# A change to a kernel

A Trainium2 kernel in Tile. Each change is traced through the code before it is run; then its result is given, and at the end why.

## The inputs

From the reference program:

~~~python
kernel_name = 'mk_xattn_ffn_d4_seqx_r4_756ab0'
~~~

The reference program's inputs, by name, type and shape:

~~~text
x: float32 [16, 256, 256]
ctx_2048: float32 [16, 256, 512]
itok_Bx1_68_817: int32 [16, 1]
mask_BxS2_if0: int32 [16, 256]
mask_BxS2_ik0: int32 [16, 256]
mask_BxS2_fk1: float32 [16, 256]
L0_xattn_b: float32 [256]
L0_ffn_router_w: float32 [256, 8]
L0_ffn_w1: float32 [8, 256, 1024]
L0_ffn_w2: float32 [8, 1024, 256]
L0_ffn_bias: float32 [1, 1, 256]
L1_xattn_W_in: float32 [256, 256]
L1_xattn_b_in: float32 [256]
L1_xattn_g_res: float32 [256]
L1_xattn_g_init: float32 [512]
L1_ffn_gate_w: float32 [8, 256]
L1_ffn_w_gate: float32 [8, 256, 352]
L1_ffn_w_up: float32 [8, 256, 352]
L1_ffn_w_down: float32 [8, 352, 256]
L1_ffn_sw_gate: float32 [256, 352]
L1_ffn_sw_up: float32 [256, 352]
L1_ffn_sw_down: float32 [352, 256]
L1_ffn_shared_gate_w: float32 [1, 256]
L2_xattn_b: float32 [1]
L2_ffn_n1_w: float32 [256]
L2_ffn_n2_w: float32 [256]
L2_ffn_wq: float32 [256, 256]
L2_ffn_wk: float32 [256, 256]
L2_ffn_wv: float32 [256, 256]
L2_ffn_wo: float32 [256, 256]
L2_ffn_qn_w: float32 [16]
L2_ffn_kn_w: float32 [16]
L2_ffn_gate_w: float32 [4, 256]
L2_ffn_e0_up: float32 [512, 256]
L2_ffn_e0_down: float32 [256, 512]
L2_ffn_e1_w1: float32 [512, 256]
L2_ffn_e1_w2: float32 [512, 256]
L2_ffn_e1_down: float32 [256, 512]
L2_ffn_e2_l1: float32 [512, 256]
L2_ffn_e2_l2: float32 [512, 512]
L2_ffn_e2_l3: float32 [512, 512]
L2_ffn_e2_l4: float32 [256, 512]
L2_ffn_e3_down: float32 [256, 256]
L2_ffn_e3_up: float32 [512, 256]
L2_ffn_e3_out: float32 [256, 512]
L3_xattn_W_src: float32 [512, 512]
L3_xattn_b_src: float32 [512]
L3_xattn_W_tgt: float32 [256, 256]
L3_xattn_b_tgt: float32 [256]
L3_xattn_W_out: float32 [256, 512]
L3_xattn_b_out: float32 [256]
L3_ffn_weight: float32 [256, 256]
L3_ffn_bias: float32 [256]
~~~

## The kernel

This version passes the check below. Parts that the changes do not touch are left out, as marked.

~~~python
import math
from contextlib import ExitStack
import concourse.bass as bass
import concourse.tile as tile
from concourse import mybir, bass_isa
from concourse.masks import make_identity
from concourse._compat import with_exitstack
F32 = mybir.dt.float32
BF16 = mybir.dt.bfloat16
I32 = mybir.dt.int32
U32 = mybir.dt.uint32
AF = mybir.ActivationFunctionType
ALU = mybir.AluOpType
AX = mybir.AxisListType
PSUM = bass.MemoryType.PSUM
DRAM = bass.MemoryType.DRAM
P = 128
B, S, D = 16, 256, 256
NT = B * 2
# ... lines 20 to 25 stand in the diff
@with_exitstack
def tile_kernel(ctx: ExitStack, tc: tile.TileContext, a, out):
    nc = tc.nc
    V, A, G, T = nc.vector, nc.scalar, nc.gpsimd, nc.tensor
    dma = nc.sync.dma_start
    const = ctx.enter_context(tc.tile_pool(name="const", bufs=1))
    aw = ctx.enter_context(tc.tile_pool(name="aw", bufs=2))
    sm = ctx.enter_context(tc.tile_pool(name="sm", bufs=4))
    ps = {}
    def psums(stack, name, mm, tr, acc):
        for k, n in (("mm", mm), ("tr", tr), ("acc", acc)):
            ps[k] = stack.enter_context(tc.tile_pool(name=f"{name}_{k}", bufs=n, space=PSUM))
    def pmm():
        return ps["mm"].tile([P, 512], F32, name="pmm", tag="pmm")
    def ptr():
        return ps["tr"].tile([P, 512], F32, name="ptr", tag="ptr")
    def pacc():
        return ps["acc"].tile([P, 512], F32, name="pacc", tag="pacc")
    def ct(shape, name, dt=F32):
        return const.tile(shape, dt, name=name, tag=name)
    def small(n, name, dt=F32, bufs=4):
        return sm.tile([P, n], dt, name=name, tag=name, bufs=bufs)
    ident = ct([P, P], "ident")
# ... lines 49 to 51 left out
    ones_bf = ct([P, P], "ones_bf", BF16)
# ... lines 53 to 58 left out
    for c in range(2):
        for j in range(4):
            for k in range(3):
                G.affine_select(
                    selw[:, c, :], selw[:, c, :], [[0, P]], ALU.not_equal, 1.0,
                    base=-(32 * j + 2 * k + c), channel_multiplier=1,
# ... lines 65 to 68 left out
    iota = ct([P, 256], "iota")
    G.iota(iota, [[1, 256]], base=0, channel_multiplier=0, allow_small_or_imprecise_dtypes=True)
    desc = ct([P, 8], "desc")
    G.iota(desc, [[-1, 8]], base=8, channel_multiplier=0, allow_small_or_imprecise_dtypes=True)
    def row_bc(ap, n, name, pool=const):
        t = pool.tile([P, n], F32, name=name, tag=name)
        dma(t, ap.unsqueeze(0).to_broadcast([P, n]))
        return t
    def col(ap, c, name, pool=const):
        t = pool.tile([P, c], F32, name=name, tag=name)
# ... lines 79 to 84 stand in the diff
        turn[0] ^= 1
        if turn[0] if on is None else on is V:
            if scale is None:
                V.tensor_copy(dst, src)
            else:
                V.tensor_scalar(dst, src, scale, None, ALU.mult)
        else:
            if scale is None:
                A.copy(dst, src)
            else:
                A.activation(dst, src, AF.Copy, scale=scale)
    def rsqrt(dst, src, mul, add, n):
        t = small(n, f"rsq{n}")
        G.tensor_scalar(t, src, mul, add, ALU.mult, ALU.add)
        G.tensor_tensor(dst, t, neghalf[:, :n], ALU.pow)
    def ln_stats(b, premul=1.0):
        mv = sm.tile([P, 2, 2], F32, name="mv", tag="mv")
# ... lines 102 to 108 left out
    def normed(dst, b, t, mv, r, split=None):
        src = xs[b][:, t, :]
        if split:
            src = src.rearrange("p (h d) -> p h d", d=split)
        V.tensor_scalar(dst, src, mv[:, t, 0:1], r[:, t : t + 1], ALU.subtract, ALU.mult)
# ... lines 114 to 120 left out
    def transposed(dst, src, scale=None, on=None):
        p = ptr().rearrange("p (c t) -> p c t", c=2)
        for c in range(2):
            for t in range(2):
                T.transpose(p[:, c, t * P : (t + 1) * P], src[:, t, c * P : (c + 1) * P], ident)
        if scale is None:
            evac(dst, p, on=on)
        else:
            for c in range(2):
                evac(dst[:, c, :], p[:, c, :], scale[:, c : c + 1])
# ... lines 131 to 134 left out
            return pool.tile([P, 512], F32, name="big", tag="big", bufs=bufs)
        return tile_
    def score_max(cp, t, QT, KT, n, put, mask=None, causal=False):
# ... lines 138 to 142 left out
        for i in range(2):
            c = 2 * cp + i
            for j in range(4):
                rows = slice(32 * j, 32 * j + n)
# ... lines 147 to 152 left out
    def probs(cp, kc, QT, KT, n, bias, scale, minus=None, mask=None, causal=False):
# ... lines 154 to 158 left out
        for i in range(2):
            c = 2 * cp + i
            if minus is not None:
                for j in range(4):
                    rows = slice(32 * j, 32 * j + 32)
                    T.matmul(sc[j][:, i, :], lhsT=sel[rows, i, :], rhs=minus[rows, :], start=True, stop=False)
            for j in range(4):
                rows = slice(32 * j, 32 * j + n)
# ... lines 167 to 184 left out
    def heads_transposed(dst, src, h0, on=None):
# ... lines 186 to 188 left out
        evac(dst, p, on=on)
# ... lines 190 to 258 left out
    def top2(pr, n, E, ohs, ms):
        cand = sm.tile([P, n, E], F32, name=f"cand{n}", tag=f"cand{n}", bufs=2)
        cm = small(n, f"cm{n}", bufs=2)
        dbc = desc[:, 8 - E :].unsqueeze(1).to_broadcast([P, n, E])
        for k in range(2):
            V.tensor_reduce(ms[k], pr, AX.X, ALU.max)
            V.tensor_tensor(cand, pr, ms[k].unsqueeze(2).to_broadcast([P, n, E]), ALU.is_equal)
            V.tensor_tensor(cand, cand, dbc, ALU.mult)
            V.tensor_reduce(cm, cand, AX.X, ALU.max)
            V.tensor_tensor(ohs[k], cand, cm.unsqueeze(2).to_broadcast([P, n, E]), ALU.is_equal)
            if k == 0:
                V.tensor_scalar(cand, ohs[0], -2.0, None, ALU.mult)
                V.tensor_tensor(pr, pr, cand, ALU.add)
    def at_work(b):
        return 0 <= b < B
    def do(f, b, *more):
        if at_work(b):
            f(b, *more)
# ... lines 277 to 280 left out
    with ExitStack() as l01:
        c01 = l01.enter_context(tc.tile_pool(name="c01", bufs=1))
        dram = l01.enter_context(tc.tile_pool(name="dram", bufs=1, space=DRAM))
        xe = [dram.tile([8 * CAP, D], F32, name=f"xe{k}", tag=f"xe{k}") for k in range(2)]
        ye = [dram.tile([8 * CAP + 1, D], F32, name=f"ye{k}", tag=f"ye{k}") for k in range(2)]
        def t01(shape, name, dt=F32):
            return c01.tile(shape, dt, name=name, tag=name)
        idx4 = [t01([P, 8, 2], f"idx{g}", U32) for g in range(B // 4)]
        wk4 = [t01([P, 2, 8], f"wk{g}") for g in range(B // 4)]
        def idx(b, t, k):
            return idx4[b // 4][:, 2 * (b % 4) + t, k : k + 1]
# ... lines 292 to 298 stand in the diff
            ring[0] = rings(at[0], 10)
            psums(l0, "ps0", 6, 1, 1)
            l0.enter_context(tc.manual_schedule(engines={mybir.EngineType.PE}))
            bk = c0.tile([B, S], F32, name="bk")
            dma(bk, a["L0_b"].unsqueeze(0).to_broadcast([B, S]))
            lens_i = c0.tile([B, 1], I32, name="lens_i")
            dma(lens_i, a["itok"])
            lens = c0.tile([B, 1], F32, name="lens")
            V.tensor_copy(lens, lens_i)
            bias = c0.tile([B, S], F32, name="bias")
            V.tensor_scalar(bias, iota[:B], lens, -1.0e12, ALU.is_ge, ALU.mult)
            V.tensor_tensor(bias, bias, bk, ALU.add)
            biasd = dram.tile([B, S], F32, name="biasd", tag="biasd")
# ... lines 312 to 322 stand in the diff
            V.memset(zero, 0.0)
            for k in range(2):
                for i in range(4):
                    dma(xe[k][i * 1024 : (i + 1) * 1024, :].rearrange("(p r) d -> p (r d)", p=P), zero)
                dma(ye[k][8 * CAP :, :], zero[0:1, :D])
            qpads = []
            for i in range(4):
                q = c0.tile([P, 16, 32], F32, name=f"qpad{i}")
                V.memset(q, 0.0)
                V.memset(q[:, :, 16], 1.0)
                qpads.append(q)
            kpads, vpads = [], []
            for i in range(3):
                k = c0.tile([P, 4, S], F32, name=f"kpad{i}")
                V.memset(k, 1.0)
                kpads.append(k)
# ... lines 339 to 344 stand in the diff
            def prepare(b):
                dma(xs[b], a["x"][b].rearrange("(t p) d -> p t d", p=P))
                val = load_v(b)
                KT = KTs[b] = kpads[b % 3]
                for j in range(4):
                    dma(
                        KT[32 * j : 32 * j + 16, :, :],
                        a["ctxT"][b, :D, :].rearrange("(c j i) k -> j i c k", j=4, i=16)[j],
                    )
                    dma(KT[32 * j + 16 : 32 * j + 17, :, :], biasd[b : b + 1, :].unsqueeze(1).to_broadcast([1, 4, S]))
                va = vas[b] = vpads[b % 3]
                G.tensor_copy(va[:, :, :, :16], val.rearrange("p k (h d) -> p k h d", d=16))
                mv, r = ln_stats(b, 16.0)
# ... lines 358 to 380 left out
            def back(b, t):
                p = ptr()
                for c in range(4):
                    T.transpose(p[:, c * P : (c + 1) * P], oTs[b][:, c, t * P : (t + 1) * P], ident)
                o = at[0].tile([P, D], F32, name="o", tag="o", bufs=3)
                normalized(t, p.rearrange("p (h d) -> p h d", d=32), o.rearrange("p (h d) -> p h d", d=16))
                G.tensor_tensor(xs[b][:, t, :], xs[b][:, t, :], o, ALU.add)
                if t == 1:
                    mv, r = ln_stats(b)
# ... lines 390 to 395 stand in the diff
            def router(b):
                g = b // 4
                if b % 4 == 0:
                    lgs[g] = sm.tile([P, 8, 8], F32, name="lg0", tag="lg0", bufs=2)
                p = ptr()
# ... lines 401 to 407 left out
                if b % 4 == 3:
                    pr = sm.tile([P, 8, 8], F32, name="pr0", tag="pr0", bufs=2)
# ... lines 410 to 412 left out
            def slots(g):
                oh = lgs.pop(g)
# ... lines 415 to 423 left out
                pos = sm.tile([P, 16, 8], F32, name="pos", tag="pos", bufs=2)
# ... lines 425 to 427 left out
                slot = small(16, "slot", bufs=2)
# ... lines 429 to 432 left out
                first = small(16, "first", bufs=2)
# ... lines 434 to 437 left out
                for b in range(4 * g, 4 * g + 4):
                    for t in range(2):
                        for k in range(2):
                            G.indirect_dma_start(
                                out=xe[k], out_offset=bass.IndirectOffsetOnAxis(ap=idx(b, t, k), axis=0),
                                in_=xns[b][:, t, :], in_offset=None,
                                bounds_check=8 * CAP - 1, oob_is_err=False,
                            )
            prepare(0)
            for t in range(2):
                queries(0, t, QTs)
            for b in range(-1, B + 1):
                do(prepare, b + 2)
                for u in range(4):
                    do(exps, b, u)
                    if u == 0:
                        do(back, b - 1, 0)
                    if u == 1:
                        do(queries, b + 2, 0, QTs)
                    if u == 2:
# ... lines 458 to 465 left out
                    if u == 2:
                        do(queries, b + 1, 0, QMs)
                    do(values, b, u)
# ... lines 469 to 475 stand in the diff
                dma(w1, a["w1"][e].rearrange("(c p) f -> p c f", p=P))
                w2 = w0p.tile([P, 8, D], F32, name="w2", tag="w2")
                dma(w2, a["w2"][e].rearrange("(c p) d -> p c d", p=P))
                for k in range(2):
# ... lines 480 to 482 left out
                    for c in range(2):
                        p = ptr()
# ... lines 485 to 487 left out
                    hT = []
                    for f in range(8):
# ... lines 490 to 493 left out
                        A.activation(h, p, AF.Gelu_apprx_tanh)
                        hT.append(h)
                    yo = e0.tile([P, 4, D], F32, name="yo", tag="yo")
                    for s in range(4):
                        p = pacc()
                        for f in range(8):
# ... lines 500 to 571 stand in the diff
                        G.indirect_dma_start(
                            out=y, out_offset=None, in_=ye[k],
# ... lines 574 to 676 stand in the diff
        t = pool.tile([P, k, n1 - n0], F32, name=name, tag=tag or name, bufs=bufs)
        dma(t, a[name][:, n0:n1].rearrange("(c p) n -> p c n", p=P))
        return t
    with ExitStack() as l2:
        c2 = l2.enter_context(tc.tile_pool(name="c2", bufs=1))
        def t2(shape, name, dt=F32):
            return c2.tile(shape, dt, name=name, tag=name)
        dram2 = l2.enter_context(tc.tile_pool(name="dram2", bufs=1, space=DRAM))
        xfd = [dram2.tile([P, 2, S], F32, name=f"xfd{b}", tag=f"xfd{b}") for b in range(B)]
        lg = t2([P, NT, 4], "lg2")
        e0u, e0d = weight(c2, "e0_upT", D, 0, 512), weight(c2, "e0_downT", 512, M, D)
        with ExitStack() as l2a:
            ca = l2a.enter_context(tc.tile_pool(name="ca", bufs=1))
            wp = at[0] = l2a.enter_context(tc.tile_pool(name="at2", bufs=2))
# ... lines 691 to 727 left out
            for i in range(3):
                v = ta([P, 2, 16, 32], f"vpad2{i}")
                G.memset(v, 1.0)
                vpads.append(v)
            kmi = ta([NT, P], "kmi", I32)
            dma(kmi, a["kmask"].rearrange("b (t p) -> (b t) p", p=P))
            kmf = ta([NT, P], "kmf")
            V.tensor_scalar(kmf, kmi, -1.0, 1.0, ALU.mult, ALU.add)
            p = ptr()
            T.transpose(p[:, :NT], kmf, ident[:NT, :NT])
            kcol = ta([P, NT], "kcol")
            V.tensor_scalar(kcol, p[:, :NT], -MASKED, b0, ALU.mult, ALU.add)
# ... lines 740 to 747 stand in the diff
                mb = wp.tile([P, S], BF16, name="mb", tag="mb")
                G.tensor_scalar(mb, mi, 1.0, MASKED, ALU.subtract, ALU.mult)
                mv, r = ln_stats(b, 32.0)
                xns[b] = aw.tile([P, 2, D], F32, name="xn", tag="xn", bufs=3)
                for t in range(2):
                    normed(xns[b][:, t, :], b, t, mv, r)
                QT = wp.tile([P, 2, S], F32, name="QTx", tag="QTx")
                uT = wp.tile([P, 2, S], F32, name="uT", tag="uT")
                X[b] = Heads32(b, QT, KT, val, mb, lambda kc: kcol[:, 2 * b + kc : 2 * b + kc + 1], 1.0, b0, uT)
# ... lines 757 to 765 left out
            def prepare(b):
                mv, r = ln_stats(b)
                rr = rms_of_normed(mv, r, 1.1920929e-07)
                hhs[b] = wp.tile([P, 2, D], F32, name="hh", tag="hh")
                s2 = small(2, "s2")
# ... lines 771 to 773 left out
                hTs[b] = wp.tile([P, 2, S], F32, name="hT", tag="hT", bufs=1)
                KTs[b] = wp.tile([P, 4, S], F32, name="KT", tag="KT", bufs=3)
# ... lines 776 to 783 left out
            def project(b, t):
                tok = slice(t * P, (t + 1) * P)
# ... lines 786 to 798 left out
                ss = small(32, "ss32")
# ... lines 800 to 808 left out
            def heads(b, t):
                tok = slice(t * P, (t + 1) * P)
# ... lines 811 to 846 left out
            def out_project(b):
                mv, r = stats.pop(b)
                xn = wp.tile([P, 2, D], F32, name="xc", tag="xc")
# ... lines 850 to 852 left out
                ss = small(2, "ss")
# ... lines 854 to 860 left out
                V.tensor_tensor(xn[:, :, M:], xn[:, :, M:], p[:, :, : D - M], ALU.add)
                for t in range(2):
                    G.tensor_tensor(xs[b][:, t, :], xs[b][:, t, :], xn[:, t, :], ALU.add)
                    A.activation(hh[:, t, :], xn[:, t, :], AF.Square, accum_out=ss[:, t : t + 1])
                r2 = small(2, "r2")
                rsqrt(r2, ss, 1.0 / D, 1.1920929e-07, 2)
# ... lines 867 to 873 stand in the diff
                p, xf = ptr(), xfs.pop(b)
                for t in range(2):
                    for c in range(2):
                        T.matmul(
                            p[:, 4 * t : 4 * t + 4], lhsT=xf[:, c, t * P : (t + 1) * P], rhs=gw2[:, c, :],
                            start=(c == 0), stop=(c == 1),
                        )
                V.tensor_scalar(
                    lg[:, 2 * b : 2 * b + 2, :], p[:, :8].rearrange("p (t e) -> p t e", t=2), FMAX, -FMAX, ALU.min, ALU.max
                )
# ... lines 884 to 930 left out
        wp = l2.enter_context(tc.tile_pool(name="wp2", bufs=2))
# ... lines 932 to 941 left out
        pr = t2([P, NT, 4], "pr2")
        oh = t2([P, 2, NT, 4], "oh2")
        m12 = t2([P, 2, NT], "m122")
# ... lines 945 to 947 left out
        msum = t2([P, NT], "msum2")
# ... lines 949 to 972 left out
        def down(w, hs, e, tb):
            for s in range(4):
# ... lines 975 to 978 left out
                xt = xs[i // 2][:, i % 2, M:]
                V.scalar_tensor_tensor(xt, p[:, : D - M], wts[:, i, e : e + 1], xt, ALU.mult, ALU.add)
        with tc.manual_schedule(engines={mybir.EngineType.PE}):
# ... lines 982 to 989 left out
            ):
                for tb in range(0, 8, 2):
                    xf = [[xfT[:, c, i * 512 : (i + 1) * 512] for c in range(2)] for i in (tb, tb + 1)]
# ... lines 993 to 998 left out
    with ExitStack() as l3:
        c3 = l3.enter_context(tc.tile_pool(name="c3", bufs=1))
        wp = at[0] = l3.enter_context(tc.tile_pool(name="wp3", bufs=2))
        ring[0] = rings(at[0], 10)
        def t3(shape, name, dt=F32):
# ... lines 1004 to 1040 left out
        V.tensor_reduce(wmax, wf, AX.XY, ALU.max, apply_absolute_value=True)
# ... lines 1042 to 1046 left out
        X, tTs, cTs, mrbs, xns = {}, {}, {}, {}, {}
# ... lines 1048 to 1055 left out
            xns[b] = aw.tile([P, 2, D], F32, name="xn", tag="xn", bufs=3)
# ... lines 1057 to 1182 left out
    for name, of, swapped in _INS:
# ... lines 1184 to 1192 left out
~~~

## The check

Each version is built for the chip and then run in the instruction-level simulator with its race detector on. The run must end, and the outputs must be finite and agree with the reference within bounds. A version can fail by a data race, a semaphore race, a deadlock, NaN or inf, wrong values, a read of memory that it has not written, or a refusal by the build. The simulator fills memory that was never written with NaN and refuses most reads of bytes that still belong to an earlier tile. Tile gives a tile its slot at its first write; tiles of one tag take their slots in the order in which the code first writes them, while other ready work may be reordered; a deadlock over slots is found when the kernel is built.

## Change 1, to the kernel above

~~~diff
--- before.py
+++ after.py
@@ -20,6 +20,8 @@
 CAP = B * S // 8
 BIG = 3.0e38
 FMAX = 3.4028234663852886e38
+BLK = 256
+NBLK = (2 * B * S + 8 * (BLK - 1)) // BLK
 MASKED = 2.0 ** 100
 ATTN_SCALE3 = 1.0 / math.sqrt(32.0)
 SSM_EPS = 0.001
@@ -79,6 +81,18 @@
         with nc.allow_non_contiguous_dma(reason="a vector of parameters"):
             dma(t, ap.rearrange("(c p) -> p c", p=P))
         return t
+    keep = ctx.enter_context(tc.tile_pool(name="keep", bufs=1, space=DRAM))
+    xslots = keep.tile([NBLK * BLK, D], F32, name="xslots")
+    yslots = keep.tile([NBLK * BLK, D], F32, name="yslots")
+    idx1 = ct([P, 2, NT], "idx1", U32)
+    wk1 = ct([P, 2, NT], "wk1")
+    steps1 = ct([P, B], "steps1")
+    G.iota(steps1, [[BLK, B]], base=0, channel_multiplier=0, allow_small_or_imprecise_dtypes=True)
+    before = ct([P, P], "before")
+    V.memset(before, 1.0)
+    G.affine_select(before, before, [[1, P]], ALU.is_gt, 0.0, base=0, channel_multiplier=-1)
+    ones = ct([P, P], "ones")
+    V.memset(ones, 1.0)
     xs = [ct([P, 2, D], f"x{b}") for b in range(B)]
     turn = [0]
     def evac(dst, src, scale=None, on=None):
@@ -292,7 +306,7 @@
         def wk(b, t, k):
             return wk4[b // 4][:, k, 2 * (b % 4) + t : 2 * (b % 4) + t + 1]
         w0 = l01.enter_context(ExitStack())
-        w0p = w0.enter_context(tc.tile_pool(name="w0p", bufs=2))
+        w0p = w0.enter_context(tc.tile_pool(name="w0p", bufs=2, side="right"))
         with ExitStack() as l0:
             c0 = l0.enter_context(tc.tile_pool(name="c0", bufs=1))
             at[0] = l0.enter_context(tc.tile_pool(name="at0", bufs=2))
@@ -312,11 +326,6 @@
             dma(biasd, bias)
             rw = c0.tile([P, 2, 8], F32, name="rw")
             dma(rw, a["router_w"].rearrange("(c p) e -> p c e", p=P))
-            before = c0.tile([P, P], F32, name="before")
-            V.memset(before, 1.0)
-            G.affine_select(before, before, [[1, P]], ALU.is_gt, 0.0, base=0, channel_multiplier=-1)
-            ones = c0.tile([P, P], F32, name="ones")
-            V.memset(ones, 1.0)
             eoff = c0.tile([P, 8], F32, name="eoff")
             G.iota(eoff, [[CAP, 8]], base=0, channel_multiplier=0, allow_small_or_imprecise_dtypes=True)
             zero = c0.tile([P, 2048], F32, name="zero")
@@ -339,6 +348,7 @@
                 v = c0.tile([P, 2, 16, 32], F32, name=f"vpad{i}")
                 G.memset(v, 1.0)
                 vpads.append(v)
+            bias0 = row_bc(a["L0_bias"].rearrange("o q d -> (o q d)"), D, "bias0", c0)
             carry = [c0.tile([P, 16], F32, name="carry0")]
             V.memset(carry[0], 0.0)
             KTs, vas, qps, QTs, QMs, oTs, Os, pTs, xns, xnTs, lgs = ({} for _ in range(11))
@@ -390,6 +400,7 @@
                     xns[b] = at[0].tile([P, 2, D], F32, name="xn0", tag="xn0", bufs=8)
                     for tt in range(2):
                         normed(xns[b][:, tt, :], b, tt, mv, r)
+                        G.tensor_tensor(xs[b][:, tt, :], xs[b][:, tt, :], bias0, ALU.add)
             def turned(b):
                 xnTs[b] = aw.tile([P, 2, S], F32, name="xnT", tag="xnT")
                 transposed(xnTs[b], xns[b], on=A)
@@ -469,7 +480,96 @@
                 do(router, b - 1)
                 do(queries, b + 1, 1, QMs)
             slots(3)
-        psums(l01, "ps1", 4, 2, 2)
+        c1 = l01.enter_context(tc.tile_pool(name="c1", bufs=1))
+        wpE = l01.enter_context(ExitStack())
+        wp = wpE.enter_context(tc.tile_pool(name="wpE", bufs=2))
+        def t1(shape, name, dt=F32):
+            return c1.tile(shape, dt, name=name, tag=name)
+        g_init = row_bc(a["g_init"][:D], D, "g_init", c1)
+        b_in = row_bc(a["b_in"], D, "b_in", c1)
+        g_res = col(a["g_res"], 2, "g_res", c1)
+        w_in = t1([P, 2, D], "w_in")
+        dma(w_in, a["W_inT"].rearrange("(c p) e -> p c e", p=P))
+        gw = t1([P, 2, 9], "gw")
+        with nc.allow_non_contiguous_dma(reason="a column of parameters"):
+            dma(gw[:, :, :8], a["L1_gate_wT"].rearrange("(c p) e -> p c e", p=P))
+            dma(gw[:, :, 8:], a["shared_gate_wT"].rearrange("(c p) e -> p c e", p=P))
+        iop = t1([P, 2], "iop")
+        G.iota(iop, [[P, 2]], base=0, channel_multiplier=1, allow_small_or_imprecise_dtypes=True)
+        tri = t1([P, 2, S], "tri")
+        V.memset(tri, 1.0)
+        decay = t1([P, 2, S], "decay")
+        V.memset(decay, 0.0)
+        for c in range(2):
+            G.affine_select(tri[:, c, :], tri[:, c, :], [[1, S]], ALU.is_ge, 0.0, base=-P * c, channel_multiplier=-1)
+            for k in range(14):
+                G.affine_select(
+                    decay[:, c, :], decay[:, c, :], [[1, S]], ALU.not_equal,
+                    math.exp(-SSM_EPS) * (-math.expm1(-SSM_EPS)) ** k, base=-P * c - k, channel_multiplier=-1,
+                )
+        marked = t1([P, 2, B], "marked")
+        plug = t1([P, 2, B], "plug")
+        ends = t1([P, 2, B], "ends")
+        def cumulated(dst, src):
+            for lc in range(2):
+                p = pacc()
+                for c in range(lc + 1):
+                    T.matmul(p[:, :B], lhsT=tri[:, c, lc * P : (lc + 1) * P], rhs=src[:, c, :], start=(c == 0), stop=(c == lc))
+                V.tensor_scalar(dst[:, lc, :], p[:, :B], -1.0, None, ALU.add)
+        def patch_ends():
+            pl_i = t1([B, S], "pl_i", I32)
+            dma(pl_i, a["plens"])
+            pl = t1([B, S], "pl")
+            V.tensor_copy(pl, pl_i)
+            plT = t1([P, 2, B], "plT")
+            for c in range(2):
+                p = ptr()
+                T.transpose(p[:, :B], pl[:, c * P : (c + 1) * P], ident[:B, :B])
+                V.tensor_copy(plT[:, c, :], p[:, :B])
+            cumulated(ends, plT)
+            wrap = t1([P, 2, B], "wrap")
+            V.tensor_scalar(wrap, ends, 0.0, float(S), ALU.is_lt, ALU.mult)
+            V.tensor_tensor(ends, ends, wrap, ALU.add)
+        def mark(b):
+            p = pacc()
+            hit = wp.tile([P, 2, S], BF16, name="hit", tag="hit")
+            for c in range(2):
+                V.tensor_scalar(hit[:, c, :], iota, ends[:, c, b : b + 1], None, ALU.is_equal)
+            for lc in range(2):
+                for c in range(2):
+                    T.matmul(p[:, lc : lc + 1], lhsT=hit[:, c, lc * P : (lc + 1) * P], rhs=ones_bf[:, :1], start=(c == 0), stop=(c == 1))
+            V.tensor_scalar(marked[:, :, b], p[:, 0:2], 1.0, None, ALU.min)
+        def plugs():
+            cumulated(plug, marked)
+            V.tensor_scalar(plug, plug, 0.0, float(S - 1), ALU.max, ALU.min)
+        deps, takes, hs1, hT1, xnT1 = {}, {}, {}, {}, {}
+        def patches(b):
+            cx = wp.tile([P, 2, 512], F32, name="cx", tag="cx")
+            dma(cx, a["ctx"][b].rearrange("(c p) d -> p c d", p=P))
+            ss = small(2, "ss")
+            u = wp.tile([P, 2, D], F32, name="u", tag="u")
+            for c in range(2):
+                junk = wp.tile([P, 512], F32, name="junk", tag="junk", bufs=1)
+                A.activation(junk, cx[:, c, :], AF.Square, accum_out=ss[:, c : c + 1])
+            rp = small(2, "rp")
+            rsqrt(rp, ss, 1.0 / 512.0, 1e-5, 2)
+            for c in range(2):
+                V.scalar_tensor_tensor(u[:, c, :], cx[:, c, :D], rp[:, c : c + 1], g_init, ALU.mult, ALU.mult)
+            dep = deps[b] = wp.tile([P, 2, D], F32, name="dep", tag="dep", bufs=4)
+            p = pmm().rearrange("p (c d) -> p c d", c=2)
+            for lc in range(2):
+                for c in range(lc + 1):
+                    T.matmul(p[:, lc, :], lhsT=decay[:, c, lc * P : (lc + 1) * P], rhs=u[:, c, :], start=(c == 0), stop=(c == lc))
+            V.tensor_tensor(dep, p, b_in.unsqueeze(1).to_broadcast([P, 2, D]), ALU.add)
+            p = ptr()
+            for lc in range(2):
+                T.transpose(p[:, lc * P : (lc + 1) * P], plug[:, lc, b : b + 1].to_broadcast([P, P]), ident)
+            take = takes[b] = wp.tile([P, 2, S], F32, name="take", tag="take", bufs=4)
+            for c in range(2):
+                V.tensor_scalar(take[:, c, :], p[:, :S], iop[:, c : c + 1], None, ALU.is_equal)
+        psE = l01.enter_context(ExitStack())
+        psums(psE, "ps1", 4, 2, 2)
+        patch_ends()
         with tc.tile_pool(name="e0", bufs=2) as e0:
             for e in range(8):
                 w1 = w0p.tile([P, 2, 1024], F32, name="w1", tag="w1")
@@ -500,72 +600,21 @@
                             T.matmul(p[:, :D], lhsT=hT[f][:, s * P : (s + 1) * P], rhs=w2[:, f, :], start=(f == 0), stop=(f == 7))
                         V.tensor_copy(yo[:, s, :], p[:, :D])
                     dma(ye[k][e * CAP : (e + 1) * CAP, :].rearrange("(s p) d -> p s d", p=P), yo)
+                for b in range(4 * e, min(4 * e + 4, B)):
+                    mark(b)
+                if e == 4:
+                    plugs()
+                if e > 5:
+                    patches(e - 6)
+        psE.close()
         w0.close()
         with ExitStack() as l1:
-            c1 = l1.enter_context(tc.tile_pool(name="c1", bufs=1))
-            w1p = l1.enter_context(tc.tile_pool(name="w1p", bufs=2))
-            wp = l1.enter_context(tc.tile_pool(name="wp", bufs=2))
-            def t1(shape, name, dt=F32):
-                return c1.tile(shape, dt, name=name, tag=name)
-            bias0 = row_bc(a["L0_bias"].rearrange("o q d -> (o q d)"), D, "bias0", c1)
-            b_in = row_bc(a["b_in"], D, "b_in", c1)
-            g_init = row_bc(a["g_init"][:D], D, "g_init", c1)
-            g_res = col(a["g_res"], 2, "g_res", c1)
-            w_in = t1([P, 2, D], "w_in")
-            dma(w_in, a["W_inT"].rearrange("(c p) e -> p c e", p=P))
-            gw = t1([P, 2, 9], "gw")
-            with nc.allow_non_contiguous_dma(reason="a column of parameters"):
-                dma(gw[:, :, :8], a["L1_gate_wT"].rearrange("(c p) e -> p c e", p=P))
-                dma(gw[:, :, 8:], a["shared_gate_wT"].rearrange("(c p) e -> p c e", p=P))
-            iop = t1([P, 2], "iop")
-            G.iota(iop, [[P, 2]], base=0, channel_multiplier=1, allow_small_or_imprecise_dtypes=True)
-            tri = t1([P, 2, S], "tri")
-            V.memset(tri, 1.0)
-            decay = t1([P, 2, S], "decay")
-            V.memset(decay, 0.0)
-            for c in range(2):
-                G.affine_select(tri[:, c, :], tri[:, c, :], [[1, S]], ALU.is_ge, 0.0, base=-P * c, channel_multiplier=-1)
-                for k in range(14):
-                    G.affine_select(
-                        decay[:, c, :], decay[:, c, :], [[1, S]], ALU.not_equal,
-                        math.exp(-SSM_EPS) * (-math.expm1(-SSM_EPS)) ** k, base=-P * c - k, channel_multiplier=-1,
-                    )
-            pl_i = t1([B, S], "pl_i", I32)
-            dma(pl_i, a["plens"])
-            pl = t1([B, S], "pl")
-            V.tensor_copy(pl, pl_i)
-            plT = t1([P, 2, B], "plT")
-            for c in range(2):
-                p = ptr()
-                T.transpose(p[:, :B], pl[:, c * P : (c + 1) * P], ident[:B, :B])
-                V.tensor_copy(plT[:, c, :], p[:, :B])
-            def cumulated(dst, src):
-                for lc in range(2):
-                    p = pacc()
-                    for c in range(lc + 1):
-                        T.matmul(p[:, :B], lhsT=tri[:, c, lc * P : (lc + 1) * P], rhs=src[:, c, :], start=(c == 0), stop=(c == lc))
-                    V.tensor_scalar(dst[:, lc, :], p[:, :B], -1.0, None, ALU.add)
-            ends = t1([P, 2, B], "ends")
-            cumulated(ends, plT)
-            wrap = t1([P, 2, B], "wrap")
-            V.tensor_scalar(wrap, ends, 0.0, float(S), ALU.is_lt, ALU.mult)
-            V.tensor_tensor(ends, ends, wrap, ALU.add)
-            marked = t1([P, 2, B], "marked")
-            for b in range(B):
-                p = pacc()
-                hit = wp.tile([P, 2, S], BF16, name="hit", tag="hit")
-                for c in range(2):
-                    V.tensor_scalar(hit[:, c, :], iota, ends[:, c, b : b + 1], None, ALU.is_equal)
-                for lc in range(2):
-                    for c in range(2):
-                        T.matmul(p[:, lc : lc + 1], lhsT=hit[:, c, lc * P : (lc + 1) * P], rhs=ones_bf[:, :1], start=(c == 0), stop=(c == 1))
-                V.tensor_scalar(marked[:, :, b], p[:, 0:2], 1.0, None, ALU.min)
-            plug = t1([P, 2, B], "plug")
-            cumulated(plug, marked)
-            V.tensor_scalar(plug, plug, 0.0, float(S - 1), ALU.max, ALU.min)
-            xT = t1([P, 2, B * S], "xT")
+            xnS = l1.enter_context(ExitStack())
+            xnp = xnS.enter_context(tc.tile_pool(name="xnp", bufs=1, side="right"))
+            xn1 = [xnp.tile([P, 2, D], F32, name=f"xn1{b}", tag=f"xn1{b}") for b in range(B)]
+            xTd = [dram.tile([P, 2, S], F32, name=f"xTd{b}", tag=f"xTd{b}") for b in range(B)]
             lg = t1([P, NT, 9], "lg")
-            for b in range(B):
+            def gather(b):
                 for t in range(2):
                     for k in range(2):
                         y = wp.tile([P, D], F32, name=f"y{k}", tag=f"y{k}", bufs=2)
@@ -574,103 +623,234 @@
                             in_offset=bass.IndirectOffsetOnAxis(ap=idx(b, t, k), axis=0),
                         )
                         V.scalar_tensor_tensor(xs[b][:, t, :], y, wk(b, t, k), xs[b][:, t, :], ALU.mult, ALU.add)
-                    G.tensor_tensor(xs[b][:, t, :], xs[b][:, t, :], bias0, ALU.add)
-                cx = wp.tile([P, 2, 512], F32, name="cx", tag="cx")
-                dma(cx, a["ctx"][b].rearrange("(c p) d -> p c d", p=P))
-                ss = small(2, "ss")
-                u = wp.tile([P, 2, D], F32, name="u", tag="u")
-                for c in range(2):
-                    junk = wp.tile([P, 512], F32, name="junk", tag="junk", bufs=1)
-                    A.activation(junk, cx[:, c, :], AF.Square, accum_out=ss[:, c : c + 1])
-                rp = small(2, "rp")
-                rsqrt(rp, ss, 1.0 / 512.0, 1e-5, 2)
-                for c in range(2):
-                    V.scalar_tensor_tensor(u[:, c, :], cx[:, c, :D], rp[:, c : c + 1], g_init, ALU.mult, ALU.mult)
-                dep = wp.tile([P, 2, D], F32, name="dep", tag="dep")
-                p = pmm().rearrange("p (c d) -> p c d", c=2)
-                for lc in range(2):
-                    for c in range(lc + 1):
-                        T.matmul(p[:, lc, :], lhsT=decay[:, c, lc * P : (lc + 1) * P], rhs=u[:, c, :], start=(c == 0), stop=(c == lc))
-                evac(dep, p)
-                p = ptr()
-                for lc in range(2):
-                    T.transpose(p[:, lc * P : (lc + 1) * P], plug[:, lc, b : b + 1].to_broadcast([P, P]), ident)
-                take = wp.tile([P, 2, S], F32, name="take", tag="take")
-                for c in range(2):
-                    V.tensor_scalar(take[:, c, :], p[:, :S], iop[:, c : c + 1], None, ALU.is_equal)
                 mv, r = ln_stats(b)
                 rr = rms_of_normed(mv, r, 1e-5)
                 s2 = small(2, "s2")
                 G.tensor_tensor(s2, r, rr, ALU.mult)
-                xn = aw.tile([P, 2, D], F32, name="xn", tag="xn", bufs=3)
-                for t in range(2):
-                    normed(xn[:, t, :], b, t, mv, s2)
-                hT = aw.tile([P, 2, S], F32, name="xnT", tag="xnT")
-                transposed(hT, xn, g_res)
+                hs1[b] = aw.tile([P, 2, D], F32, name="xn", tag="xn", bufs=3)
+                for t in range(2):
+                    normed(hs1[b][:, t, :], b, t, mv, s2)
+            def turned1(b):
+                hT1[b] = aw.tile([P, 2, S], F32, name="xnT", tag="xnT")
+                p = ptr().rearrange("p (c t) -> p c t", c=2)
+                for c in range(2):
+                    for t in range(2):
+                        T.transpose(p[:, c, t * P : (t + 1) * P], hs1[b][:, t, c * P : (c + 1) * P], ident)
+                for c in range(2):
+                    evac(hT1[b][:, c, :], p[:, c, :], g_res[:, c : c + 1], on=A)
+                del hs1[b]
+            def depool(b):
+                dep, take, hT = deps.pop(b), takes.pop(b), hT1.pop(b)
+                p = pmm().rearrange("p (t d) -> p t d", t=2)
                 for t in range(2):
                     tok = slice(t * P, (t + 1) * P)
-                    p = pacc()
                     for c in range(2):
-                        T.matmul(p[:, :D], lhsT=hT[:, c, tok], rhs=w_in[:, c, :], start=(c == 0), stop=False)
+                        T.matmul(p[:, t, :], lhsT=hT[:, c, tok], rhs=w_in[:, c, :], start=(c == 0), stop=False)
                     for c in range(2):
-                        T.matmul(p[:, :D], lhsT=take[:, c, tok], rhs=dep[:, c, :], start=False, stop=(c == 1))
-                    V.tensor_tensor(xs[b][:, t, :], xs[b][:, t, :], p[:, :D], ALU.add)
-                    G.tensor_tensor(xs[b][:, t, :], xs[b][:, t, :], b_in, ALU.add)
+                        T.matmul(p[:, t, :], lhsT=take[:, c, tok], rhs=dep[:, c, :], start=False, stop=(c == 1))
+                V.tensor_tensor(xs[b], xs[b], p, ALU.add)
                 mv, r = ln_stats(b)
-                xn = aw.tile([P, 2, D], F32, name="xn", tag="xn", bufs=3)
-                for t in range(2):
-                    normed(xn[:, t, :], b, t, mv, r)
-                transposed(xT[:, :, b * S : (b + 1) * S], xn)
-                p = pacc()
-                for t in range(2):
-                    tok = slice(b * S + t * P, b * S + (t + 1) * P)
+                for t in range(2):
+                    normed(xn1[b][:, t, :], b, t, mv, r)
+            def experts_in(b):
+                xnT1[b] = wp.tile([P, 2, S], F32, name="xnT1", tag="xnT1", bufs=3)
+                transposed(xnT1[b], xn1[b], on=A)
+                dma(xTd[b], xnT1[b])
+            def gates(b):
+                p, xT = pacc(), xnT1.pop(b)
+                for t in range(2):
                     for c in range(2):
-                        T.matmul(p[:, 16 * t : 16 * t + 9], lhsT=xT[:, c, tok], rhs=gw[:, c, :], start=(c == 0), stop=(c == 1))
+                        T.matmul(
+                            p[:, 16 * t : 16 * t + 9], lhsT=xT[:, c, t * P : (t + 1) * P], rhs=gw[:, c, :],
+                            start=(c == 0), stop=(c == 1),
+                        )
                 V.tensor_copy(lg[:, 2 * b : 2 * b + 2, :], p[:, :32].rearrange("p (t e) -> p t e", t=2)[:, :, :9])
-            comb = t1([P, NT, 9], "comb")
+            psA = l1.enter_context(ExitStack())
+            psums(psA, "psa", 3, 3, 2)
+            with tc.manual_schedule(engines={mybir.EngineType.PE}):
+                for s in range(-1, B + 2):
+                    do(gather, s + 1)
+                    do(experts_in, s - 1)
+                    do(turned1, s)
+                    if s > -1:
+                        do(patches, s + 2)
+                    do(gates, s - 1)
+                    do(depool, s)
+            psA.close()
+            wpE.close()
+            rt = l1.enter_context(tc.tile_pool(name="rt", bufs=1))
+            wp = l1.enter_context(tc.tile_pool(name="wp", bufs=2))
+            def t1(shape, name, dt=F32):
+                return rt.tile(shape, dt, name=name, tag=name)
+            sw = [t1([P, 2, 352], n) for n in ("swg", "swu")]
+            for t, n in zip(sw, ("sw_gate", "sw_up")):
+                dma(t, a[n].rearrange("(c p) i -> p c i", p=P))
+            swd = t1([P, 3, D], "swd")
+            dma(swd[:, :2, :], a["sw_down"][:256, :].rearrange("(c p) d -> p c d", p=P))
+            dma(swd[:96, 2, :], a["sw_down"][256:, :])
+            comb = t1([P, NT, 8], "comb")
+            sgate = t1([P, NT], "sgate")
             pr = t1([P, NT, 8], "pr1")
             oh = t1([P, 2, NT, 8], "oh1")
-            m12 = t1([P, 2, NT], "m12")
             softmax(pr, lg[:, :, :8], NT, 8)
-            A.activation(comb[:, :, 8], lg[:, :, 8], AF.Sigmoid)
-            top2(pr, NT, 8, [oh[:, k] for k in range(2)], [m12[:, k] for k in range(2)])
+            A.activation(sgate, lg[:, :, 8], AF.Sigmoid)
+            top2(pr, NT, 8, [oh[:, k] for k in range(2)], [wk1[:, k] for k in range(2)])
             msum = t1([P, NT], "msum")
-            V.tensor_tensor(msum, m12[:, 0], m12[:, 1], ALU.add)
+            V.tensor_tensor(msum, wk1[:, 0], wk1[:, 1], ALU.add)
             V.reciprocal(msum, msum)
             for k in range(2):
-                V.tensor_tensor(m12[:, k], m12[:, k], msum, ALU.mult)
-                V.tensor_tensor(oh[:, k], oh[:, k], m12[:, k].unsqueeze(2).to_broadcast([P, NT, 8]), ALU.mult)
-            V.tensor_tensor(comb[:, :, :8], oh[:, 0], oh[:, 1], ALU.add)
-            for e in range(9):
-                wg = w1p.tile([P, 2, 352], F32, name="wg", tag="wg")
-                wu = w1p.tile([P, 2, 352], F32, name="wu", tag="wu")
-                wd = w1p.tile([P, 3, D], F32, name="wd", tag="wd")
-                sg, su, sd = (a[n] if e == 8 else a[m][e] for n, m in (("sw_gate", "w_gate"), ("sw_up", "w_up"), ("sw_down", "w_down")))
-                dma(wg, sg.rearrange("(c p) i -> p c i", p=P))
-                dma(wu, su.rearrange("(c p) i -> p c i", p=P))
-                dma(wd[:, :2, :], sd[:256, :].rearrange("(c p) d -> p c d", p=P))
-                dma(wd[:96, 2, :], sd[256:, :])
-                for tb in range(8):
-                    tok = slice(tb * 512, (tb + 1) * 512)
-                    hT = []
-                    for i in range(3):
-                        n = min(P, 352 - i * P)
-                        pg, pu = pmm(), pmm()
-                        for p, w in ((pg, wg), (pu, wu)):
-                            for c in range(2):
-                                T.matmul(p[:n], lhsT=w[:, c, i * P : i * P + n], rhs=xT[:, c, tok], start=(c == 0), stop=(c == 1))
-                        sl = wp.tile([P, 512], F32, name="sl", tag="sl", bufs=3)
-                        A.activation(sl[:n], pg[:n], AF.Silu)
-                        h = wp.tile([P, 512], F32, name="h1", tag="h1", bufs=6)
-                        V.tensor_tensor(h[:n], sl[:n], pu[:n], ALU.mult)
-                        hT.append((h, n))
-                    for s in range(4):
-                        i = 4 * tb + s
-                        p = pacc()
-                        for k, (h, n) in enumerate(hT):
-                            T.matmul(p[:, :D], lhsT=h[:n, s * P : (s + 1) * P], rhs=wd[:n, k, :], start=(k == 0), stop=(k == 2))
-                        xt = xs[i // 2][:, i % 2, :]
-                        V.scalar_tensor_tensor(xt, p[:, :D], comb[:, i, e : e + 1], xt, ALU.mult, ALU.add)
+                V.tensor_tensor(wk1[:, k], wk1[:, k], msum, ALU.mult)
+            psums(l1, "psb", 5, 1, 2)
+            l1.enter_context(tc.manual_schedule(engines={mybir.EngineType.PE}))
+            flat = "p t e -> p (t e)"
+            pos = t1([P, 2, NT, 8], "pos1")
+            tot = [t1([P, NT, 8], f"tot{i}") for i in range(2)]
+            p = [pmm() for _ in range(4)]
+            for k in range(2):
+                T.matmul(p[k][:, :D], lhsT=before, rhs=oh[:, k].rearrange(flat), start=True, stop=True)
+                T.matmul(p[2 + k][:, :D], lhsT=ones, rhs=oh[:, k].rearrange(flat), start=True, stop=True)
+            V.tensor_copy(pos[:, 0].rearrange(flat), p[0][:, :D])
+            V.tensor_copy(tot[1].rearrange(flat), p[2][:, :D])
+            V.tensor_tensor(pos[:, 1].rearrange(flat), tot[1].rearrange(flat), p[1][:, :D], ALU.add)
+            V.tensor_tensor(tot[0].rearrange(flat), tot[1].rearrange(flat), p[3][:, :D], ALU.add)
+            own = t1([P, NT, 8], "own")
+            V.tensor_copy(own, tot[0])
+            step, i = 1, 0
+            while step < NT:
+                V.tensor_copy(tot[1 - i][:, :step, :], tot[i][:, :step, :])
+                V.tensor_tensor(tot[1 - i][:, step:, :], tot[i][:, step:, :], tot[i][:, : NT - step, :], ALU.add)
+                step, i = 2 * step, 1 - i
+            total = tot[i][:, NT - 1, :]
+            earlier = tot[1 - i]
+            V.tensor_tensor(earlier, tot[i], own, ALU.subtract)
+            big = t1([P, 8, B], "big1")
+            V.tensor_tensor(
+                big, total.unsqueeze(2).to_broadcast([P, 8, B]),
+                steps1.unsqueeze(1).to_broadcast([P, 8, B]), ALU.is_gt,
+            )
+            upto = [t1([P, 8], f"upto{i}") for i in range(2)]
+            V.tensor_reduce(upto[0], big, AX.X, ALU.add)
+            nblk = t1([P, 8], "nblk")
+            V.tensor_copy(nblk, upto[0])
+            i = 0
+            for step in (1, 2, 4):
+                V.tensor_copy(upto[1 - i][:, :step], upto[i][:, :step])
+                V.tensor_tensor(upto[1 - i][:, step:], upto[i][:, step:], upto[i][:, : 8 - step], ALU.add)
+                i = 1 - i
+            first = t1([P, 8], "first1")
+            V.tensor_tensor(first, upto[i], nblk, ALU.subtract)
+            V.tensor_scalar(first, first, float(BLK), None, ALU.mult)
+            V.tensor_tensor(earlier, earlier, first.unsqueeze(1).to_broadcast([P, NT, 8]), ALU.add)
+            slot = t1([P, 2, NT], "slot1")
+            for k in range(2):
+                V.tensor_tensor(pos[:, k], pos[:, k], earlier, ALU.add)
+                V.tensor_tensor(pos[:, k], pos[:, k], oh[:, k], ALU.mult)
+                V.tensor_reduce(slot[:, k], pos[:, k], AX.X, ALU.add)
+            V.tensor_copy(idx1, slot)
+            past = t1([1, NBLK, 8], "past")
+            V.tensor_tensor(
+                past, upto[i][:1].unsqueeze(1).to_broadcast([1, NBLK, 8]),
+                iota[:1, :NBLK].unsqueeze(2).to_broadcast([1, NBLK, 8]), ALU.is_le,
+            )
+            whof = t1([1, NBLK], "whof")
+            V.tensor_reduce(whof, past, AX.X, ALU.add)
+            V.tensor_scalar(whof, whof, 7.0, None, ALU.min)
+            who = t1([1, NBLK], "who", I32)
+            V.tensor_copy(who, whof)
+            for b in range(B):
+                for t in range(2):
+                    for k in range(2):
+                        G.indirect_dma_start(
+                            out=xslots, out_offset=bass.IndirectOffsetOnAxis(ap=idx1[:, k, 2 * b + t : 2 * b + t + 1], axis=0),
+                            in_=xn1[b][:, t, :], in_offset=None,
+                        )
+            xnS.close()
+            w1p = l1.enter_context(tc.tile_pool(name="w1p", bufs=2, side="right"))
+            def gate_up(wg, wu, src, h, n0, n):
+                pg, pu = pmm(), pmm()
+                for p, w in ((pg, wg), (pu, wu)):
+                    for c in range(2):
+                        T.matmul(p[:n], lhsT=w[:, c, n0 : n0 + n], rhs=src[:, c, :], start=(c == 0), stop=(c == 1))
+                sl = wp.tile([P, 512], F32, name="sl", tag="sl")
+                A.activation(sl[:n], pg[:n], AF.Silu)
+                V.tensor_tensor(h[:n], sl[:n], pu[:n], ALU.mult)
+            def shared_down(tb, hT):
+                for s in range(4):
+                    i = 4 * tb + s
+                    p = pacc()
+                    for k, (h, n) in enumerate(hT):
+                        T.matmul(p[:, :D], lhsT=h[:n, s * P : (s + 1) * P], rhs=swd[:n, k, :], start=(k == 0), stop=(k == 2))
+                    xt = xs[i // 2][:, i % 2, :]
+                    V.scalar_tensor_tensor(xt, p[:, :D], sgate[:, i : i + 1], xt, ALU.mult, ALU.add)
+            last = None
+            for tb in range(8):
+                hT = []
+                xT = wp.tile([P, 2, 512], F32, name="xT", tag="xT", bufs=3)
+                for i in range(2):
+                    dma(xT[:, :, i * S : (i + 1) * S], xTd[2 * tb + i])
+                for i in range(3):
+                    n = min(P, 352 - i * P)
+                    h = wp.tile([P, 512], F32, name="h1", tag="h1", bufs=6)
+                    gate_up(sw[0], sw[1], xT, h, i * P, n)
+                    hT.append((h, n))
+                if last:
+                    shared_down(*last)
+                last = (tb, hT)
+            shared_down(*last)
+            W, xi1, h1s = {}, {}, {}
+            def fetch(n):
+                e = nc.sync.value_load(who[0:1, n : n + 1], min_val=0, max_val=7)
+                W[n] = [w1p.tile([P, 2, 352], F32, name=m, tag=m, bufs=3) for m in ("wg", "wu")]
+                W[n].append(w1p.tile([P, 3, D], F32, name="wd", tag="wd", bufs=3))
+                for t, m in zip(W[n], ("w_gate", "w_up")):
+                    dma(t, a[m][bass.ds(e, 1)].rearrange("o (c p) i -> p (o c) i", p=P))
+                src = a["w_down"][bass.ds(e, 1)]
+                dma(W[n][2][:, :2, :], src[:, :256, :].rearrange("o (c p) d -> p (o c) d", p=P))
+                dma(W[n][2][:96, 2, :], src[:, 256:, :].rearrange("o p d -> p (o d)"))
+                xi1[n] = w1p.tile([P, 2, D], F32, name="xi1", tag="xi1", bufs=3)
+                dma(xi1[n], xslots[n * BLK : (n + 1) * BLK, :].rearrange("(s p) d -> p s d", p=P))
+            def block_in(n):
+                x = w1p.tile([P, 2, BLK], F32, name="xi1T", tag="xi1T")
+                transposed(x, xi1.pop(n), on=A)
+                xi1[n] = x
+            def block_up(n):
+                x, (wg, wu, _) = xi1.pop(n), W[n]
+                pg, pu, p2 = (pmm().rearrange("p (i t) -> p i t", i=2) for _ in range(3))
+                for p, w in ((pg, wg), (pu, wu)):
+                    for i in range(2):
+                        for c in range(2):
+                            T.matmul(p[:, i, :], lhsT=w[:, c, i * P : (i + 1) * P], rhs=x[:, c, :], start=(c == 0), stop=(c == 1))
+                for i, w in enumerate((wg, wu)):
+                    for c in range(2):
+                        T.matmul(p2[:96, i, :], lhsT=w[:, c, 256:352], rhs=x[:, c, :], start=(c == 0), stop=(c == 1))
+                h = h1s[n] = w1p.tile([P, 3, BLK], F32, name="hb", tag="hb")
+                sl = w1p.tile([P, 3, BLK], F32, name="slb", tag="slb", bufs=1)
+                A.activation(sl[:, :2, :], pg, AF.Silu)
+                A.activation(sl[:96, 2, :], p2[:96, 0, :], AF.Silu)
+                V.tensor_tensor(h[:, :2, :], sl[:, :2, :], pu, ALU.mult)
+                V.tensor_tensor(h[:96, 2, :], sl[:96, 2, :], p2[:96, 1, :], ALU.mult)
+            def block_down(n):
+                h, wd = h1s.pop(n), W.pop(n)[2]
+                p = pacc().rearrange("p (t d) -> p t d", t=2)
+                for t in range(2):
+                    for k in range(3):
+                        m = P if k < 2 else 96
+                        T.matmul(p[:, t, :], lhsT=h[:m, k, t * P : (t + 1) * P], rhs=wd[:m, k, :], start=(k == 0), stop=(k == 2))
+                y = w1p.tile([P, 2, D], F32, name="yb", tag="yb")
+                V.tensor_copy(y, p)
+                dma(yslots[n * BLK : (n + 1) * BLK, :].rearrange("(s p) d -> p s d", p=P), y)
+            for n in range(2):
+                fetch(n)
+            block_in(0)
+            for n in range(NBLK + 1):
+                if n + 2 < NBLK:
+                    fetch(n + 2)
+                if n + 1 < NBLK:
+                    block_in(n + 1)
+                if n < NBLK:
+                    block_up(n)
+                if n:
+                    block_down(n - 1)
     M = 64
     def weight(pool, name, k, n0, n1, tag=None, bufs=None):
         k = k // P
@@ -740,8 +920,17 @@
             X, hhs, hTs, xns, KTs, QTs, QMs, oTs, aos, aoTs, Os, pTs, stats, xfs = ({} for _ in range(14))
             norms = ta([P, 6 * B], "norms")
             def x_prepare(b):
+                for t in range(2):
+                    for k in range(2):
+                        y = wp.tile([P, D], F32, name=f"y{k}", tag=f"y{k}", bufs=2 - k)
+                        i = 2 * b + t
+                        G.indirect_dma_start(
+                            out=y, out_offset=None, in_=yslots,
+                            in_offset=bass.IndirectOffsetOnAxis(ap=idx1[:, k, i : i + 1], axis=0),
+                        )
+                        V.scalar_tensor_tensor(xs[b][:, t, :], y, wk1[:, k, i : i + 1], xs[b][:, t, :], ALU.mult, ALU.add)
                 val = load_v(b)
-                KT = wp.tile([P, 2, S], F32, name="KTx", tag="KTx", bufs=3)
+                KT = wp.tile([P, 2, S], F32, name="KTx", tag="KTx")
                 dma(KT, a["ctxT"][b, :D, :].rearrange("(c p) k -> p c k", p=P))
                 mi = wp.tile([P, S], I32, name="mi", tag="mi")
                 dma(mi, a["kmask"][b].unsqueeze(0).to_broadcast([P, S]))
@@ -867,7 +1056,7 @@
                 for t in range(2):
                     G.tensor_scalar(hh[:, t, :], xn[:, t, :], r2[:, t : t + 1], None, ALU.mult)
             def experts_in(b):
-                xfs[b] = wp.tile([P, 2, S], F32, name="xf", tag="xf")
+                xfs[b] = wp.tile([P, 2, S], F32, name="xf", tag="xf", bufs=1)
                 transposed(xfs[b], hhs.pop((b, 1)), n2w)
                 dma(xfd[b], xfs[b])
             def gates(b):
~~~

### Trace

1. The diff, hunk by hunk.
- Constants: `BLK = 256`, `NBLK`.
- Top level: DRAM pool `keep` with `xslots` and `yslots`, and const tiles `idx1`, `wk1`, `steps1`, `before`, `ones`.
- `w0p` goes to `side="right"`. `before` and `ones` leave `c0`.
- `bias0` moves to `c0`, and its add to `back`, after `normed`.
- `c1` and `wpE` open before the layer-0 experts. `mark`, `plugs` and the first two `patches` run inside that expert loop, and `patch_ends` runs right before it. PSUM `ps1` sits in `psE`.
- Layer 1 is split into `gather`, `turned1`, `depool`, `experts_in` and `gates`, with pools `xnp` (right) and `psa` 3/3/2 and DRAM tiles `xTd`.
- Routing becomes slots: `pos1`, `tot*`, `big1`, `upto*`, `who`. `xn1` is scattered into `xslots`, the shared expert runs densely, and 39 blocks run from `xslots` to `yslots` with `w1p` (right) and `psb` 5/1/2.
- Layer 2: `x_prepare` gathers `yslots`; `KTx` goes to 2 slots and `xf` to 1.

2. Block count. `(2*16*256 + 8*255)//256` = 10232//256 = 39. The sum of ceil(n_e/256) with total 8192 is at most 39. `xslots` therefore has 39*256 = 9984 rows and every slot index is inside it.

3. Slot arithmetic. `pos[:,0]` is the exclusive count inside a tile of 128 tokens. `pos[:,1]` adds the tile's k=0 total, so the two choices do not collide. The scan over NT=32 runs steps 1, 2, 4, 8, 16 and ends with i=1. `total = tot[1][:, 31]`, and `earlier = tot[0] = tot[1] - own` is exclusive. `big` compares the total with 0, 256, ..., 3840. An expert gets at most 4096 tokens, hence 16 blocks, and B=16 covers that. The scan over 8 experts also ends at i=1, and `first` is the exclusive block start times 256. `past` counts experts whose end is at most n, clamped to 7. The mapping is right, and all values are small enough to be exact in fp32.

4. Pool nesting. `w0p` is on the right, so `w0.close()` with `c1` and `wpE` open on the left is consistent. `xnp` follows on the right, is closed after the scatters, and `w1p` takes its place. `wpE.close()` comes after `psA.close()` and before `rt`, so left order holds. PSUM: 4+2+2, then 3+3+2, then 5+1+2, each 8 banks with the earlier set closed. The layer-2 space sum cannot be formed from the printed lines. Growth there is about 1.6 KiB of const plus 3 KiB of `y`, against 2 KiB returned by `KTx` and 2 KiB by `xf`.

5. Python names. `patches` reads `wp`, which is `wpE` until the loop ends. `t1` is rebound to `rt` only after `lg` was taken from `c1`. Expert loop: e=0..3 marks b=0..15, e=4 runs `plugs`, e=6 and 7 run `patches(0)` and `patches(1)`. In the s loop, s=0 gives `patches(2)` before `depool(0)` and s=13 gives `patches(15)`. At most three `dep` and three `take` tiles are live against 4 slots. Closed.

6. Does the fixed PE order deadlock? For s: transposes of `experts_in(s-1)` read `xn1[s-1]` from the previous trip, and `turned1(s)` reads `hs1[s]` gathered one trip earlier. `xn` has 3 slots with two live. `xnT1` has 3 with one live. In the shared expert, `h1` has 6 slots and two groups of three live. No cycle.

7. Block loop slots. At trip n, `fetch(n + 2)` wants the `wd` slot of n-1 (3 slots), and `block_down(n - 1)` comes later in the code. Is that a cycle? `block_down(n-1)` needs `hb` n-1 and its own `wd`, both present, and a `pacc`. The transposes of n+1 need `xi1[n+1]`, fetched a trip earlier. None waits for `fetch(n+2)`, so PE goes on and releases the slot. `block_up` takes 3 of 5 `pmm` banks and waits only for the evacuations of n-1. `hb` has two slots: n and n-1. Closed, provided ready work may pass the waiting DMA, as stated for the scheduler.

8. PSUM accumulation. In `block_up`, `block_down`, `depool` and `patches`, two groups share a bank in different columns. Each group finishes before the next `start=True`. The Trainium skill's PSUM page says that `first_mm` clears bits, not data, and only simultaneously open groups suffer. Closed. The third chunk is read only at `[:96]`, and `p2[:96]` is what the matmuls wrote.

9. Moved arithmetic. `bias0` is added after both... the add for tt=0 follows `normed` for tt=0, which reads only `xs[b][:, 0, :]`; tt=1 likewise, and `mv, r` are already computed. `b_in` is folded into `dep`. `take` is a one-hot per token after `plug` is clamped to 0..255, so each token gets `b_in` exactly once. Closed.

10. Who writes `xslots`? The only writer is the scatter `out=xslots, ... in_=xn1[b][:, t, :]`: 16*2*2 = 64 DMAs of 128 rows, 8192 distinct rows. Reader: `dma(xi1[n], xslots[n * BLK : (n + 1) * BLK, :]...)` for every n from 0 to 38, which is 9984 rows. So 1792 rows are read without ever being written, for any routing. If the experts use fewer than 39 blocks, the tail blocks are entirely unwritten. Is there an initial fill? Layer 0 has one for its own buffer: `dma(xe[k][i * 1024 : ...], zero)`. No line does this for `xslots`, and `keep` is new.

11. Where do those rows go? The simulator holds NaN there. The DMA puts NaN in `xi1[n]`, and `block_in` sends it through `T.transpose` against `ident`. If that transposition is evaluated as `in.T @ identity`, NaN times 0 spoils every token of the 128-row tile, valid ones included. If it only moves values, NaN stays in the padding columns: `pg`, `pu`, `Silu`, `h`, then padding rows of `yb` and `yslots`. `x_prepare` gathers only the 8192 valid rows, so outputs would then stay finite. In both cases NaN passes through PE, ScalarE and VectorE on the way.

12. Weighing. Index arithmetic, pool nesting, PSUM groups and slot order closed. What remains is the 1792 padding rows of `xslots`, met on every schedule at the latest by block 38. The expected result is NaN on the way, at the fetch or transposition of the first block with padding. The doubt is whether contained NaN is tolerated; then the version could pass. A smaller doubt is layer-2 space, which cannot be summed.

Verdict before the run: it produces NaN or inf (chance of passing: 30 in 100).

### Result

The version produced NaN or inf.

~~~text
NonfiniteError: xslots_159 has 19712 nan elements, 30.078125%
~~~

## Trying a fix

Step 10 found it. The named `xslots` read has 19712 / 0.30078125 = 65536 elements, one 256-by-256 block; 19712 / 256 gives 77 unwritten rows. The repair must fill all 9984 rows before any scatter, where layer 0 already holds `zero`.

~~~diff
--- before.py
+++ after.py
@@ -335,4 +335,7 @@
                     dma(xe[k][i * 1024 : (i + 1) * 1024, :].rearrange("(p r) d -> p (r d)", p=P), zero)
                 dma(ye[k][8 * CAP :, :], zero[0:1, :D])
+            for i in range(0, NBLK * BLK, 1024):
+                n = min(1024, NBLK * BLK - i)
+                dma(xslots[i : i + n, :].rearrange("(p r) d -> p (r d)", p=P), zero[:, : n // P * D])
             qpads = []
             for i in range(4):
~~~

Nine fills of 1024 rows and one of 768, from 1536 columns of `zero`, cover 9984 rows. Tile orders the later scatters after them, so padding reads as zero and stays finite through the transposition, `Silu` and the down products. No SBUF or PSUM space is added. The remaining risk is a second fault in the later blocks or in the layer-2 gathers, which the first stop may have hidden. Chance of passing: 77 in 100.

The patched version passed the check.

The run confirms the missing fill; the patched version was not run on a chip. The patch cures the fault and keeps the whole change. It costs ten extra DMAs, which stand in the code ahead of the loads of `prepare(0)`, and writes 8192 rows that the scatters overwrite. "The repair must fill all 9984 rows" is too strong: defining the 1792 padding rows before `fetch` reads them is enough. `yslots` needs no such fill: `block_down` writes all of it.

## Why change 1 failed

The rule comes from the check and the message: a plain `dma` load of float rows of a DRAM tile that nothing has written finds NaN, and the run ends there, even if no output would depend on them. Before the change, layer 1 read `xT`, which was written for every token, and had no padding. Layer 0's own buffers `xe` were filled from `zero`.

Chip effect, not run: padding would hold leftover bytes. `x_prepare` gathers only scattered rows, so they matter only if a NaN or inf pattern crosses tokens in `T.transpose`. The Trainium skill's TensorE page gives `out = in.T @ identity`; if the chip evaluates it so, NaN times 0 would spoil valid tokens of the same tile. No run here tests that, so harm stays unclear.

The trace in hindsight. The trace's forecast of NaN was right, and step 10 decided it. Steps 11 and 12 left open whether NaN confined to padding is tolerated: the message shows that it is not. Step 11's sentence that NaN passes through PE, ScalarE and VectorE in both cases is false for this run: the message names `xslots` itself, so the run ended at the DMA that reads it in `fetch`. Step 4 could not sum the layer-2 space because lines are left out, and step 7 rested on ready work passing a waiting DMA. The patched version keeps both pieces of code and passed, so neither fails the check.

To carry over. When dense work is replaced by slots rounded up to blocks, compare the rows scattered with the rows that the block loop reads, and find the line that fills the padding of the new buffer before the first read.
